# First complete version of a two-layer equivariant GNN kernel with hand-placed semaphores: node products, gather, in-tile duplicate merge, scatter-add, and layer norm

A Trainium2 kernel in raw Bass, reviewed for correctness before it was run.

## The reference

~~~python
import numpy as np
import jax
import jax.numpy as jnp
def _softmax(x, axis=-1):
    return jax.nn.softmax(x, axis=axis)
def _gelu(x):
    return jax.nn.gelu(x, approximate=True)
def _silu(x):
    return jax.nn.silu(x)
def _sigmoid(x):
    return jax.nn.sigmoid(x)
def _layernorm(x, axis=-1, eps=1e-05):
    m = jnp.mean(x, axis=axis, keepdims=True)
    v = jnp.var(x, axis=axis, keepdims=True)
    return (x - m) / jnp.sqrt(v + eps)
def _scatter_add(tgt, idx, src, axis=0):
    return tgt.at[idx].add(src)
def _segment_sum(src, seg, n):
    return jax.ops.segment_sum(src, seg, n)
kernel_name = 'mk_gnn_resnorm_d2_gnn_r8_f4b518'
def setup_inputs(seed: int=0):
    np.random.seed(seed)
    _w = jnp.asarray
    def _rec_inputs():
        import jax
        import jax.numpy as jnp
        _gk = jax.random.key(seed)
        x = -1.686e-05 + 1 * jax.random.normal(jax.random.fold_in(_gk, 1), (6250, 160), jnp.float32)
        src = jax.random.randint(jax.random.fold_in(_gk, 2), (100000,), 0, 6250, jnp.int32)
        dst = jax.random.randint(jax.random.fold_in(_gk, 3), (100000,), 0, 6250, jnp.int32)
        _o = jnp.argsort(dst, stable=True)
        src = src[_o]
        dst = dst[_o]
        edge_attr_10 = jax.random.uniform(jax.random.fold_in(_gk, 12), (100000, 10), jnp.float32, 0.0, 1)
        edge_attr_32 = 0.000196303 + 1.00016 * jax.random.normal(jax.random.fold_in(_gk, 13), (100000, 32), jnp.float32)
        edge_attr_4 = -0.000107899 + 1.00008 * jax.random.normal(jax.random.fold_in(_gk, 14), (100000, 4), jnp.float32)
        node_vec1 = -0.00915711 + 0.999674 * jax.random.normal(jax.random.fold_in(_gk, 16), (6250, 1), jnp.float32)
        return (x, src, dst, edge_attr_10, edge_attr_32, edge_attr_4, node_vec1)
    x, src, dst, edge_attr_10, edge_attr_32, edge_attr_4, node_vec1 = _rec_inputs()
    def _L0_gnn_setup():
        import jax, jax.numpy as jnp
        import numpy as np
        MUL0_N, MUL1_N = (64, 32)
        MUL0_E, MUL1_E = (8, 8)
        MUL0_H, MUL1_H = (64, 32)
        N_NODES, N_EDGES = (6250, 100000)
        D_NODE = MUL0_N + 3 * MUL1_N
        D_EDGE = MUL0_E + 3 * MUL1_E
        D_HID = MUL0_H + 3 * MUL1_H
        def _split(x, mul0, mul1):
            s = x[..., :mul0]
            v = x[..., mul0:].reshape(x.shape[0], mul1, 3)
            return (s, v)
        def fctp_messages(x, e, W1, W2, W3, W4):
            xs, xv = _split(x, MUL0_N, MUL1_N)
            es, ev = _split(e, MUL0_E, MUL1_E)
            inv_sqrt2 = 1.0 / np.sqrt(2.0)
            s1 = jnp.einsum('ea,eb,abc->ec', xs, es, W1) * (1.0 / np.sqrt(MUL0_N * MUL0_E))
            s2 = jnp.einsum('eai,ebi,abc->ec', xv, ev, W2) * (1.0 / (np.sqrt(3.0) * np.sqrt(MUL1_N * MUL1_E)))
            out_s = (s1 + s2) * inv_sqrt2
            v1 = jnp.einsum('ea,ebi,abc->eci', xs, ev, W3) * (1.0 / np.sqrt(MUL0_N * MUL1_E))
            v2 = jnp.einsum('eai,eb,abc->eci', xv, es, W4) * (1.0 / np.sqrt(MUL1_N * MUL0_E))
            out_v = (v1 + v2) * inv_sqrt2
            return jnp.concatenate([out_s, out_v.reshape(out_v.shape[0], -1)], axis=-1)
        key = jax.random.key(seed)
        ks = jax.random.split(key, 12)
        node_features = jax.random.normal(ks[0], (N_NODES, D_NODE), dtype=jnp.float32)
        edge_index = jax.random.randint(ks[1], (2, N_EDGES), 0, N_NODES, dtype=jnp.int64)
        edge_attr_tensor = jax.random.normal(ks[2], (N_EDGES, D_EDGE), dtype=jnp.float32)
        node_attr_scalar_raw = jax.random.normal(ks[3], (N_NODES, 1), dtype=jnp.float32)
        W1 = jax.random.normal(ks[4], (MUL0_N, MUL0_E, MUL0_H), dtype=jnp.float32)
        W2 = jax.random.normal(ks[5], (MUL1_N, MUL1_E, MUL0_H), dtype=jnp.float32)
        W3 = jax.random.normal(ks[6], (MUL0_N, MUL1_E, MUL1_H), dtype=jnp.float32)
        W4 = jax.random.normal(ks[7], (MUL1_N, MUL0_E, MUL1_H), dtype=jnp.float32)
        Wm = jax.random.normal(ks[8], (D_HID, D_HID), dtype=jnp.float32) / np.sqrt(D_HID)
        bm = jnp.zeros((D_HID,), dtype=jnp.float32)
        Wu = jax.random.normal(ks[9], (D_NODE + D_HID, D_NODE), dtype=jnp.float32) / np.sqrt(D_NODE + D_HID)
        bu = jnp.zeros((D_NODE,), dtype=jnp.float32)
        return {'node_features': node_features, 'edge_index': edge_index, 'edge_attr_tensor': edge_attr_tensor, 'node_attr_scalar_raw': node_attr_scalar_raw, 'W1': W1, 'W2': W2, 'W3': W3, 'W4': W4, 'Wm': Wm, 'bm': bm, 'Wu': Wu, 'bu': bu}
    _L0_gnn_all = _L0_gnn_setup()
    _L0_gnn_in = {k: v for k, v in _L0_gnn_all.items() if k in ('W1', 'W2', 'W3', 'W4', 'Wm', 'bm', 'Wu', 'bu')}
    del _L0_gnn_all
    def _L1_gnn_setup():
        import jax, jax.numpy as jnp
        import numpy as np
        N_NODES = 6250
        N_EDGES = 100000
        MUL0, MUL1 = (64, 32)
        N_BASIS, N_RADIAL = (10, 100)
        W_NUMEL = 192
        NUM_NEIGHBORS = 16.0
        INV_SQRT3 = np.float32(1.0 / np.sqrt(3.0))
        RELU_GAIN = np.float32(np.sqrt(2.0))
        FAN_L2 = np.float32(np.sqrt(MUL0 + MUL1))
        def _fctp_scalar_attr(x0, x1, a, W0, W1):
            o0 = x0 @ W0 * a * (1.0 / np.sqrt(W0.shape[0]))
            o1 = jnp.einsum('nud,uw->nwd', x1, W1) * a[..., None] * (1.0 / np.sqrt(W1.shape[0]))
            return (o0, o1)
        key = jax.random.key(seed)
        ks = jax.random.split(key, 16)
        return {'node_input': jax.random.normal(ks[0], (N_NODES, MUL0 + 3 * MUL1), jnp.float32), 'node_attr': jnp.ones((N_NODES, 1), jnp.float32), 'edge_attr': jax.random.normal(ks[1], (N_EDGES, 4), jnp.float32), 'edge_length_embedded': jax.random.uniform(ks[2], (N_EDGES, N_BASIS), dtype=jnp.float32), 'W_si0': jax.random.normal(ks[3], (MUL0, MUL0), jnp.float32), 'W_si1': jax.random.normal(ks[4], (MUL1, MUL1), jnp.float32), 'W_l1_0': jax.random.normal(ks[5], (MUL0, MUL0), jnp.float32), 'W_l1_1': jax.random.normal(ks[6], (MUL1, MUL1), jnp.float32), 'W_l2_00': jax.random.normal(ks[7], (MUL0, MUL0), jnp.float32), 'W_l2_10': jax.random.normal(ks[8], (MUL1, MUL0), jnp.float32), 'W_l2_01': jax.random.normal(ks[9], (MUL0, MUL1), jnp.float32), 'W_l2_11': jax.random.normal(ks[10], (MUL1, MUL1), jnp.float32), 'W_fc1': jax.random.normal(ks[11], (N_BASIS, N_RADIAL), jnp.float32), 'W_fc2': jax.random.normal(ks[12], (N_RADIAL, W_NUMEL), jnp.float32), 'edge_src': jax.random.randint(ks[13], (N_EDGES,), 0, N_NODES), 'edge_dst': jax.random.randint(ks[14], (N_EDGES,), 0, N_NODES)}
    _L1_gnn_all = _L1_gnn_setup()
    _L1_gnn_in = {k: v for k, v in _L1_gnn_all.items() if k in ('W_si0', 'W_si1', 'W_l1_0', 'W_l1_1', 'W_l2_00', 'W_l2_10', 'W_l2_01', 'W_l2_11', 'W_fc1', 'W_fc2')}
    del _L1_gnn_all
    return {'x': x, 'src': src, 'dst': dst, 'edge_attr_10': edge_attr_10, 'edge_attr_32': edge_attr_32, 'edge_attr_4': edge_attr_4, 'node_vec1': node_vec1, 'L0_gnn_W1': _L0_gnn_in['W1'], 'L0_gnn_W2': _L0_gnn_in['W2'], 'L0_gnn_W3': _L0_gnn_in['W3'], 'L0_gnn_W4': _L0_gnn_in['W4'], 'L0_gnn_Wm': _L0_gnn_in['Wm'], 'L0_gnn_bm': _L0_gnn_in['bm'], 'L0_gnn_Wu': _L0_gnn_in['Wu'], 'L0_gnn_bu': _L0_gnn_in['bu'], 'L1_gnn_W_si0': _L1_gnn_in['W_si0'], 'L1_gnn_W_si1': _L1_gnn_in['W_si1'], 'L1_gnn_W_l1_0': _L1_gnn_in['W_l1_0'], 'L1_gnn_W_l1_1': _L1_gnn_in['W_l1_1'], 'L1_gnn_W_l2_00': _L1_gnn_in['W_l2_00'], 'L1_gnn_W_l2_10': _L1_gnn_in['W_l2_10'], 'L1_gnn_W_l2_01': _L1_gnn_in['W_l2_01'], 'L1_gnn_W_l2_11': _L1_gnn_in['W_l2_11'], 'L1_gnn_W_fc1': _L1_gnn_in['W_fc1'], 'L1_gnn_W_fc2': _L1_gnn_in['W_fc2']}
def reference(x, src, dst, edge_attr_10, edge_attr_32, edge_attr_4, node_vec1, L0_gnn_W1, L0_gnn_W2, L0_gnn_W3, L0_gnn_W4, L0_gnn_Wm, L0_gnn_bm, L0_gnn_Wu, L0_gnn_bu, L1_gnn_W_si0, L1_gnn_W_si1, L1_gnn_W_l1_0, L1_gnn_W_l1_1, L1_gnn_W_l2_00, L1_gnn_W_l2_10, L1_gnn_W_l2_01, L1_gnn_W_l2_11, L1_gnn_W_fc1, L1_gnn_W_fc2):
    import jax
    import jax.numpy as jnp
    def _L0_gnn_ref(node_features, edge_index, edge_attr_tensor, node_attr_scalar_raw, W1, W2, W3, W4, Wm, bm, Wu, bu):
        import jax, jax.numpy as jnp
        import numpy as np
        MUL0_N, MUL1_N = (64, 32)
        MUL0_E, MUL1_E = (8, 8)
        MUL0_H, MUL1_H = (64, 32)
        N_NODES, N_EDGES = (6250, 100000)
        D_NODE = MUL0_N + 3 * MUL1_N
        D_EDGE = MUL0_E + 3 * MUL1_E
        D_HID = MUL0_H + 3 * MUL1_H
        def _split(x, mul0, mul1):
            s = x[..., :mul0]
            v = x[..., mul0:].reshape(x.shape[0], mul1, 3)
            return (s, v)
        def fctp_messages(x, e, W1, W2, W3, W4):
            xs, xv = _split(x, MUL0_N, MUL1_N)
            es, ev = _split(e, MUL0_E, MUL1_E)
            inv_sqrt2 = 1.0 / np.sqrt(2.0)
            s1 = jnp.einsum('ea,eb,abc->ec', xs, es, W1) * (1.0 / np.sqrt(MUL0_N * MUL0_E))
            s2 = jnp.einsum('eai,ebi,abc->ec', xv, ev, W2) * (1.0 / (np.sqrt(3.0) * np.sqrt(MUL1_N * MUL1_E)))
            out_s = (s1 + s2) * inv_sqrt2
            v1 = jnp.einsum('ea,ebi,abc->eci', xs, ev, W3) * (1.0 / np.sqrt(MUL0_N * MUL1_E))
            v2 = jnp.einsum('eai,eb,abc->eci', xv, es, W4) * (1.0 / np.sqrt(MUL1_N * MUL0_E))
            out_v = (v1 + v2) * inv_sqrt2
            return jnp.concatenate([out_s, out_v.reshape(out_v.shape[0], -1)], axis=-1)
        row, col = (edge_index[0], edge_index[1])
        tp = fctp_messages(node_features[col], edge_attr_tensor, W1, W2, W3, W4)
        messages = tp @ Wm + bm
        agg = jax.ops.segment_sum(messages, row, num_segments=N_NODES)
        upd = jnp.concatenate([node_features, agg], axis=-1) @ Wu + bu
        return node_features + upd
    def _L1_gnn_ref(node_input, node_attr, edge_src, edge_dst, edge_attr, edge_length_embedded, W_si0, W_si1, W_l1_0, W_l1_1, W_l2_00, W_l2_10, W_l2_01, W_l2_11, W_fc1, W_fc2):
        import jax, jax.numpy as jnp
        import numpy as np
        N_NODES = 6250
        N_EDGES = 100000
        MUL0, MUL1 = (64, 32)
        N_BASIS, N_RADIAL = (10, 100)
        W_NUMEL = 192
        NUM_NEIGHBORS = 16.0
        INV_SQRT3 = np.float32(1.0 / np.sqrt(3.0))
        RELU_GAIN = np.float32(np.sqrt(2.0))
        FAN_L2 = np.float32(np.sqrt(MUL0 + MUL1))
        def _fctp_scalar_attr(x0, x1, a, W0, W1):
            o0 = x0 @ W0 * a * (1.0 / np.sqrt(W0.shape[0]))
            o1 = jnp.einsum('nud,uw->nwd', x1, W1) * a[..., None] * (1.0 / np.sqrt(W1.shape[0]))
            return (o0, o1)
        N = node_input.shape[0]
        x0 = node_input[:, :MUL0]
        x1 = node_input[:, MUL0:].reshape(N, MUL1, 3)
        a = node_attr
        h = jax.nn.relu(edge_length_embedded @ W_fc1 * (1.0 / np.sqrt(N_BASIS))) * RELU_GAIN
        w = h @ W_fc2 * (1.0 / np.sqrt(N_RADIAL))
        w0, w1, w2, w3 = (w[:, :64], w[:, 64:128], w[:, 128:160], w[:, 160:192])
        si0, si1 = _fctp_scalar_attr(x0, x1, a, W_si0, W_si1)
        l0, l1 = _fctp_scalar_attr(x0, x1, a, W_l1_0, W_l1_1)
        y0 = l0[edge_src]
        y1 = l1[edge_src]
        e0 = edge_attr[:, :1]
        e1 = edge_attr[:, 1:4]
        m0 = w0 * y0 * e0
        m1 = (w1 * y0)[:, :, None] * e1[:, None, :]
        m2 = (w2 * e0)[:, :, None] * y1
        m3 = w3 * jnp.einsum('eud,ed->eu', y1, e1) * INV_SQRT3
        inv = np.float32(1.0 / np.sqrt(NUM_NEIGHBORS))
        s0 = jax.ops.segment_sum(m0, edge_dst, num_segments=N) * inv
        s1 = jax.ops.segment_sum(m1, edge_dst, num_segments=N) * inv
        s2 = jax.ops.segment_sum(m2, edge_dst, num_segments=N) * inv
        s3 = jax.ops.segment_sum(m3, edge_dst, num_segments=N) * inv
        o0 = (s0 @ W_l2_00 + s3 @ W_l2_10) * a / FAN_L2
        o1 = (jnp.einsum('nud,uw->nwd', s1, W_l2_01) + jnp.einsum('nud,uw->nwd', s2, W_l2_11)) * a[..., None] / FAN_L2
        out0 = si0 + 0.5 * o0
        out1 = si1 + 0.5 * o1
        return jnp.concatenate([out0, out1.reshape(N, 3 * MUL1)], axis=1)
    edge_index = jnp.stack([src, dst])
    x = _layernorm(x + _L0_gnn_ref(x, edge_index, edge_attr_32, node_vec1, L0_gnn_W1, L0_gnn_W2, L0_gnn_W3, L0_gnn_W4, L0_gnn_Wm, L0_gnn_bm, L0_gnn_Wu, L0_gnn_bu), axis=-1)
    x = _layernorm(x + _L1_gnn_ref(x, node_vec1, src, dst, edge_attr_4, edge_attr_10, L1_gnn_W_si0, L1_gnn_W_si1, L1_gnn_W_l1_0, L1_gnn_W_l1_1, L1_gnn_W_l2_00, L1_gnn_W_l2_10, L1_gnn_W_l2_01, L1_gnn_W_l2_11, L1_gnn_W_fc1, L1_gnn_W_fc2), axis=-1)
    return x
_drawn_inputs = setup_inputs
def setup_inputs(seed=0):
    import zlib
    import numpy as np
    out = dict(_drawn_inputs(seed))
    spreads = {'L0_gnn_bm': (0.0, 0.1), 'L0_gnn_bu': (0.0, 0.28)}
    factors = {}
    for name, (base, spread) in spreads.items():
        noise = np.random.default_rng([zlib.crc32(name.encode()), seed]).standard_normal(out[name].shape)
        drawn = base * np.exp(spread * noise) if base else spread * noise
        out[name] = jnp.asarray(drawn.astype(out[name].dtype))
    for name, factor in factors.items():
        out[name] = (out[name] * factor).astype(out[name].dtype)
    return out
~~~

## The kernel

A first version; none has passed the check yet.

The kernel computes both GNN layers and their residual layer norms in six phases on one core. Layer 0 precomputes a 32×160 product table per node, gathers one row per edge and contracts it with the edge attributes. It merges equal targets inside a 128-edge tile by a matmul with an equality matrix, then scatter-adds into one of four DRAM copies, sending the duplicates to private dump rows. `Wm`, `bm` and the lower half of `Wu` are folded into one matrix, and layer 1 uses the same gather, merge and scatter scheme with its radial MLP on the tensor engine. Each phase after the setup overlaps four or five engines through counters with initial credits.

~~~python
import math
from contextlib import ExitStack
from types import SimpleNamespace
import concourse.bass as bass
from concourse import mybir
F32 = mybir.dt.float32
I32 = mybir.dt.int32
ALU = mybir.AluOpType
ACT = mybir.ActivationFunctionType
AX = mybir.AxisListType
P = 128
NODES, EDGES = 6250, 100000
BLOCKS = 50
NODE_ROWS = BLOCKS * P
TILES = 784
PAD_NODE = NODES
TABLE_ROWS = NODE_ROWS + P
DUMP = NODE_ROWS
S, V, D = 64, 32, 160
NB = 32
GW = NB * D
MW = D + 1
UW = 384
COPIES = 4
EPS = 1e-5
K1 = 1.0 / math.sqrt(S * 8) / math.sqrt(2.0)
K2 = 1.0 / (math.sqrt(3.0) * math.sqrt(V * 8)) / math.sqrt(2.0)
K3 = 1.0 / math.sqrt(S * 8) / math.sqrt(2.0)
K4 = 1.0 / math.sqrt(V * 8) / math.sqrt(2.0)
class Chain:
    def __init__(self, eng, sem, base=0):
        self.eng, self.sem, self.base, self.n = eng, sem, base, 0
    def step(self, ins):
        self.n += 1
        return ins.then_inc(self.sem, 1)
    def settle(self):
        self.eng.wait_ge(self.sem, self.base + self.n)
    def link(self, ins):
        self.step(ins)
        self.settle()
def build_program(nc, t, out):
    ctx = ExitStack()
    with ctx:
        def sb(name, shape, dt=F32, where=ctx):
            return where.enter_context(nc.sbuf_tensor(name, shape, dt))
        def ps(name, shape, where=ctx):
            return where.enter_context(nc.psum_tensor(name, shape, F32))
        def sem(name, where=ctx):
            return where.enter_context(nc.semaphore(name))
        def dram(name, shape):
            return nc.dram_tensor(name, shape, F32).ap()
        products = dram("products", (NODE_ROWS, GW))
        sums0 = [dram(f"sums0_{r}", (TABLE_ROWS, MW)) for r in range(COPIES)]
        sums1 = [dram(f"sums1_{r}", (TABLE_ROWS, UW)) for r in range(COPIES)]
        y_table = dram("y_table", (NODE_ROWS, D))
        base_table = dram("base_table", (NODE_ROWS, D))
        ident = sb("ident", [P, P])
        ones = sb("ones", [P, P])
        dump_before = sb("dump_before", [P, P])
        w1 = sb("w1", [S, 512])
        w2 = sb("w2", [96, 512])
        w3 = sb("w3", [S, 256])
        w4 = sb("w4", [96, 256])
        wm_t = sb("wm_t", [P, 2, MW])
        wu_bot = sb("wu_bot", [P, 2, D])
        wu_s = sb("wu_s", [S, D])
        wu_v = sb("wu_v", [96, D])
        bu = sb("bu", [1, D])
        wmu_a = sb("wmu_a", [P, D])
        wmu_b = sb("wmu_b", [33, D])
        w_node0 = sb("w_node0", [S, 128])
        w_node1 = sb("w_node1", [V, 64])
        w_out0 = sb("w_out0", [96, S])
        w_out1 = sb("w_out1", [96, V])
        fc1 = sb("fc1", [10, 100])
        fc2 = sb("fc2", [100, 192])
        src_col = sb("src_col", [P, TILES])
        dst_col = sb("dst_col", [P, TILES])
        src_int = sb("src_int", [P, TILES], I32)
        dst_int = sb("dst_int", [P, TILES], I32)
        a_col = sb("a_col", [P, BLOCKS])
        shared = SimpleNamespace(**{k: w for k, w in locals().items() if k not in ("self", "ctx")})
        setup_phase(nc, t, shared)
        products_phase(nc, t, shared)
        layer0_edges_any_order(nc, t, shared)
        layer0_nodes(nc, t, shared)
        layer1_edges_any_order(nc, t, shared)
        layer1_nodes(nc, t, shared, out)
def setup_phase(nc, t, v):
    with ExitStack() as local:
        sb = lambda name, shape, dt=F32: v.sb(name, shape, dt, local)
        zeros = sb("zeros", [P, 51 * MW])
        psum = v.ps("setup_psum", [P, 2, 512], local)
        loaded = v.sem("setup_loaded", local)
        cleared = v.sem("setup_cleared", local)
        zeroed = v.sem("setup_zeroed", local)
        filled = v.sem("setup_filled", local)
        scaled = v.sem("setup_scaled", local)
        merged = v.sem("setup_merged", local)
        n_loads = [0]
        with nc.Block() as block:
            @block.sync
            def _(sp):
                def load(dst, src):
                    n_loads[0] += 1
                    sp.dma_start(dst, src).then_inc(loaded, 16)
                load(v.w1[:], t["w1"])
                load(v.w3[:], t["w3"])
                load(v.w_node0[:], t["w_node0"])
                load(v.w_node1[:], t["w_node1"])
                for i in range(3):
                    load(v.w2[32 * i:32 * i + 32, :], t["w2"])
                    load(v.w4[32 * i:32 * i + 32, :], t["w4"])
                load(v.wm_t[:, 0, :], t["wm_t"][0:P, :])
                load(v.wm_t[0:32, 1, :], t["wm_t"][P:D, :])
                load(v.wu_bot[:, 0, :], t["wu_bot"][0:P, :])
                load(v.wu_bot[0:32, 1, :], t["wu_bot"][P:D, :])
                load(v.wu_s[:], t["wu_top"][0:S, :])
                load(v.wu_v[:], t["wu_top"][S:D, :])
                load(v.bu[:], t["bu"])
                load(v.w_out0[:], t["w_out0"])
                load(v.w_out1[:], t["w_out1"])
                load(v.fc1[:], t["fc1"])
                load(v.fc2[:], t["fc2"])
                load(v.src_int[:], t["src_cols"])
                load(v.dst_int[:], t["dst_cols"])
                load(v.a_col[:], t["a_cols"])
                sp.wait_ge(zeroed, 1)
                for r in range(COPIES):
                    sp.dma_start(v.sums0[r].rearrange("(p a) d -> p (a d)", p=P), zeros[:]).then_inc(cleared, 16)
                    for h in range(3):
                        sp.dma_start(v.sums1[r].rearrange("(p a) d -> p (a d)", p=P)[:, h * 17 * UW:(h + 1) * 17 * UW],
                                     zeros[:, 0:17 * UW]).then_inc(cleared, 16)
                sp.wait_ge(cleared, 16 * COPIES * 4)
            @block.gpsimd
            def _(pool):
                pool.memset(v.ident[:], 0.0).then_inc(filled, 1)
                pool.memset(v.ones[:], 1.0).then_inc(filled, 1)
                pool.iota(v.dump_before[:], [[0, P]], base=DUMP, channel_multiplier=1,
                          allow_small_or_imprecise_dtypes=True).then_inc(filled, 1)
                pool.wait_ge(filled, 3)
                pool.affine_select(out=v.ident[:], in_=v.ident[:], compare_op=ALU.not_equal, fill=1.0,
                                   base=0, pattern=[[-1, P]], channel_multiplier=1).then_inc(filled, 1)
                pool.affine_select(out=v.dump_before[:], in_=v.dump_before[:], compare_op=ALU.is_gt, fill=0.0,
                                   base=0, pattern=[[-1, P]], channel_multiplier=1).then_inc(filled, 1)
            @block.vector
            def _(dve):
                dve.memset(zeros[:], 0.0).then_inc(zeroed, 1)
                dve.wait_ge(loaded, 16 * n_loads[0])
                dve.tensor_copy(v.src_col[:], v.src_int[:])
                dve.tensor_copy(v.dst_col[:], v.dst_int[:])
                weights = vars(v)
                for name, k in (("w1", K1), ("w2", K2), ("w3", K3), ("w4", K4),
                                ("w_node0", 1.0 / math.sqrt(S)), ("w_node1", 1.0 / math.sqrt(V)),
                                ("w_out0", 0.125 / math.sqrt(96.0)), ("w_out1", 0.125 / math.sqrt(96.0)),
                                ("fc1", math.sqrt(2.0 / 10.0)), ("fc2", 0.1)):
                    dve.tensor_scalar(weights[name][:], weights[name][:], k, None, ALU.mult).then_inc(scaled, 1)
                dve.wait_ge(scaled, 10)
                dve.tensor_scalar(v.fc2[:, 160:192], v.fc2[:, 160:192], 1.0 / math.sqrt(3.0), None, ALU.mult)
                dve.wait_ge(merged, 1)
                dve.tensor_copy(v.wmu_a[:], psum[:, 0, 0:D])
                dve.tensor_copy(v.wmu_b[:], psum[0:33, 1, 0:D])
            @block.tensor
            def _(pe):
                pe.wait_ge(loaded, 16 * n_loads[0])
                for m, (m0, m1) in enumerate(((0, P), (P, MW))):
                    pe.matmul(psum[0:m1 - m0, m, 0:D], v.wm_t[:, 0, m0:m1], v.wu_bot[:, 0, :], start=True, stop=False)
                    last = pe.matmul(psum[0:m1 - m0, m, 0:D], v.wm_t[0:32, 1, m0:m1], v.wu_bot[0:32, 1, :],
                                     start=False, stop=True)
                last.then_inc(merged, 1)
def products_phase(nc, t, v):
    with ExitStack() as local:
        xs = [v.sb(f"xs{k}", [S, P], F32, local) for k in range(2)]
        xv = [v.sb(f"xv{k}", [96, P], F32, local) for k in range(2)]
        g = [v.sb(f"g{k}", [P, NB, D], F32, local) for k in range(2)]
        bank = [v.ps(f"g_bank{k}", [P, 512], local) for k in range(8)]
        x_in = [v.sem(f"x_in{k}", local) for k in range(2)]
        banks_full = v.sem("banks_full", local)
        act_done = v.sem("act_done", local)
        dve_done = v.sem("dve_done", local)
        blank = v.sem("blank", local)
        g_free = v.sem("g_free", local)
        g_out = [v.sem(f"g_out{k}", local) for k in range(2)]
        with nc.Block() as block:
            @block.gpsimd
            def _(pool):
                for k in range(2):
                    pool.memset(g[k][:], 0.0).then_inc(blank, 1)
            @block.sync
            def _(sp):
                sp.wait_ge(blank, 2)
                sp.sem_inc(g_free, 2)
                with sp.Fori(0, BLOCKS // 2) as i:
                    for k in range(2):
                        b = i * 2 + k
                        sp.wait_ge(banks_full, b + 1)
                        sp.dma_start(xs[k][:], t["x_t"][0:S, bass.ds(b * P, P)]).then_inc(x_in[k], 16)
                        sp.dma_start(xv[k][:], t["x_t"][S:D, bass.ds(b * P, P)]).then_inc(x_in[k], 16)
                    for k in range(2):
                        b = i * 2 + k
                        sp.wait_ge(act_done, b + 2)
                        sp.wait_ge(dve_done, b + 2)
                        sp.dma_start(v.products[bass.ds(b * P, P), :], g[k][:].rearrange("p b d -> p (b d)")).then_inc(g_out[k], 16)
                        sp.wait_ge(g_out[k], i * 16 + 16)
                        sp.sem_inc(g_free, 1)
            @block.tensor
            def _(pe):
                pe.sem_inc(banks_full, 2)
                with pe.Fori(0, BLOCKS // 2) as i:
                    for k in range(2):
                        b = i * 2 + k
                        pe.wait_ge(x_in[k], i * 32 + 32)
                        pe.wait_ge(act_done, b + 1)
                        pe.wait_ge(dve_done, b + 1)
                        pe.matmul(bank[0][:], xs[k][:], v.w1[:], start=True, stop=True)
                        for c in range(3):
                            lo, hi = 32 * c, 32 * c + 32
                            pe.matmul(bank[1 + c][:], xv[k][lo:hi, :], v.w2[lo:hi, :], start=True, stop=True)
                            pe.matmul(bank[4 + c][:, 0:256], xv[k][lo:hi, :], v.w4[lo:hi, :], start=True, stop=True)
                        pe.matmul(bank[7][:, 0:256], xs[k][:], v.w3[:], start=True, stop=True).then_inc(banks_full, 1)
            @block.scalar
            def _(act):
                act.sem_inc(act_done, 1)
                with act.Fori(0, BLOCKS // 2) as i:
                    for k in range(2):
                        b = i * 2 + k
                        act.wait_ge(g_free, b + 1)
                        act.wait_ge(banks_full, b + 3)
                        for q in range(3):
                            last = act.copy(g[k][:, 8 * q:8 * q + 8, 0:S], bank[q][:].rearrange("p (b c) -> p b c", c=S))
                        last.then_inc(act_done, 1)
            @block.vector
            def _(dve):
                dve.sem_inc(dve_done, 1)
                with dve.Fori(0, BLOCKS // 2) as i:
                    for k in range(2):
                        b = i * 2 + k
                        dve.wait_ge(g_free, b + 1)
                        dve.wait_ge(banks_full, b + 3)
                        dve.tensor_copy(g[k][:, 24:32, 0:S], bank[3][:].rearrange("p (b c) -> p b c", c=S))
                        for c in range(3):
                            dve.tensor_copy(g[k][:, 0:8, S + 32 * c:S + 32 * c + 32],
                                            bank[4 + c][:, 0:256].rearrange("p (b c) -> p b c", c=V))
                        for c in range(3):
                            last = dve.tensor_copy(g[k][:, 8 + 8 * c:16 + 8 * c, S + 32 * c:S + 32 * c + 32],
                                                   bank[7][:, 0:256].rearrange("p (b c) -> p b c", c=V))
                        last.then_inc(dve_done, 1)
def layer0_edges_any_order(nc, t, v):
    with ExitStack() as local:
        U = COPIES
        rows = [v.sb(f"rows{k}", [P, NB, D], F32, local) for k in range(2)]
        e = v.sb("e", [P, U, NB], F32, local)
        targets = v.sb("targets", [P, U, P], I32, local)
        same = v.sb("same", [P, U, P], F32, local)
        scratch = v.sb("scratch", [P, U, P], F32, local)
        dup = v.sb("dup", [P, U], F32, local)
        msg = v.sb("msg", [P, U, MW], F32, local)
        total = v.sb("total", [P, U, MW], F32, local)
        source_idx = [v.sb(f"source_idx{k}", [P, 1], I32, local) for k in range(U)]
        target_idx = [v.sb(f"target_idx{k}", [P, 1], I32, local) for k in range(U)]
        summed = [v.ps(f"summed{k}", [P, 512], local) for k in range(U)]
        edges_in = [v.sem(f"edges_in{k}", local) for k in range(U)]
        rows_in = [v.sem(f"rows_in{k}", local) for k in range(U)]
        scattered = [v.sem(f"scattered{k}", local) for k in range(U)]
        idx_ready = v.sem("idx_ready", local)
        prepared = v.sem("prepared", local)
        messages = v.sem("messages", local)
        sums_ready = v.sem("sums_ready", local)
        totals = v.sem("totals", local)
        scatter_done = v.sem("scatter_done", local)
        passed = v.sem("passed", local)
        ones_set = v.sem("ones_set", local)
        STEPS = 5
        with nc.Block() as block:
            @block.sync
            def _(sp):
                with sp.Fori(0, TILES // U) as i:
                    for k in range(U):
                        tile = i * U + k
                        sp.wait_ge(sums_ready, tile + 1)
                        sp.dma_start(e[:, k, :], t["e32_cols"][:, bass.ds(tile, 1), :].rearrange("p a b -> p (a b)")).then_inc(edges_in[k], 16)
                        sp.dma_start(targets[:, k, :], t["src_rows"][bass.ds(tile, 1), :].broadcast_to([P, P])).then_inc(edges_in[k], 16)
            @block.gpsimd
            def _(pool):
                pool.sem_inc(scatter_done, U)
                def gather(i, k):
                    tile = i * U + k
                    pool.wait_ge(messages, tile + 1)
                    pool.wait_ge(idx_ready, tile + 1)
                    pool.sem_inc(passed, 1)
                    pool.indirect_dma_start(rows[k % 2][:].rearrange("p b d -> p (b d)"), None, v.products[:, :],
                                            bass.IndirectOffsetOnAxis(source_idx[k][:, 0:1], 0)).then_inc(rows_in[k], 16)
                def scatter(i, k):
                    tile = i * U + k
                    pool.wait_ge(totals, tile + 1)
                    pool.sem_inc(passed, 1)
                    pool.indirect_dma_start(v.sums0[k][:, :], bass.IndirectOffsetOnAxis(target_idx[k][:, 0:1], 0),
                                            total[:, k, :], None, compute_op=ALU.add).then_inc(scattered[k], 16)
                    pool.wait_ge(scattered[k], i * 16 + 16)
                    pool.sem_inc(scatter_done, 1)
                with pool.Fori(0, TILES // U) as i:
                    for k in range(U):
                        gather(i, k)
                        if k:
                            scatter(i, k - 1)
                    scatter(i, U - 1)
            @block.vector
            def _(dve):
                dve.memset(msg[:, :, D:MW], 1.0).then_inc(ones_set, 1)
                dve.wait_ge(ones_set, 1)
                dve.sem_inc(messages, 2)
                with dve.Fori(0, TILES // U) as i:
                    for k in range(U):
                        tile = i * U + k
                        chain = Chain(dve, prepared, tile * STEPS)
                        dve.wait_ge(scatter_done, tile + 1)
                        dve.tensor_copy(source_idx[k][:], v.dst_int[:, bass.ds(tile, 1)]).then_inc(idx_ready, 1)
                        dve.wait_ge(edges_in[k], i * 32 + 32)
                        chain.link(dve.tensor_scalar(same[:, k, :], targets[:, k, :], v.src_col[:, bass.ds(tile, 1)], None, ALU.is_equal))
                        chain.link(dve.tensor_tensor(scratch[:, k, :], same[:, k, :], v.dump_before[:], ALU.mult))
                        chain.link(dve.tensor_reduce(dup[:, k:k + 1], scratch[:, k, :], AX.X, ALU.max))
                        chain.step(dve.tensor_tensor(target_idx[k][:], dup[:, k:k + 1], v.src_col[:, bass.ds(tile, 1)], ALU.max))
                        dve.wait_ge(rows_in[k], i * 16 + 16)
                        chain.link(dve.tensor_tensor(rows[k % 2][:], rows[k % 2][:],
                                                     e[:, k, :].unsqueeze(2).broadcast_to([P, NB, D]), ALU.mult))
                        assert chain.n == STEPS
                        dve.tensor_reduce(msg[:, k, 0:D], rows[k % 2][:].rearrange("p b c -> p c b"), AX.X, ALU.add).then_inc(messages, 1)
            @block.tensor
            def _(pe):
                pe.sem_inc(sums_ready, U)
                with pe.Fori(0, TILES // U) as i:
                    for k in range(U):
                        tile = i * U + k
                        pe.wait_ge(messages, tile + 3)
                        pe.matmul(summed[k][:, 0:MW], same[:, k, :], msg[:, k, :], start=True, stop=True).then_inc(sums_ready, 1)
            @block.scalar
            def _(act):
                with act.Fori(0, TILES // U) as i:
                    for k in range(U):
                        tile = i * U + k
                        act.wait_ge(scatter_done, tile + 1)
                        act.wait_ge(sums_ready, tile + 5)
                        act.copy(total[:, k, :], summed[k][:, 0:MW]).then_inc(totals, 1)
def normalise(dve, act_wait, chain, raw, stats, outs, signal, passed):
    chain.link(dve.bn_stats(stats[:, 0:6], raw))
    dve.sem_inc(passed, 1)
    chain.link(dve.bn_aggr(stats[:, 6:8], stats[:, 0:6]))
    dve.tensor_scalar_add(stats[:, 8:9], stats[:, 7:8], EPS).then_inc(signal, 1)
    act_wait()
    chain.link(dve.reciprocal(stats[:, 10:11], stats[:, 9:10]))
    for out_view, in_view in outs:
        chain.step(dve.tensor_scalar(out_view, in_view, stats[:, 6:7], stats[:, 10:11], ALU.subtract, ALU.mult))
    chain.settle()
def layer0_nodes(nc, t, v):
    with ExitStack() as local:
        sb = lambda name, shape: [v.sb(f"{name}{k}", shape, F32, local) for k in range(2)]
        x, xs, xv = sb("n_x", [P, D]), sb("n_xs", [S, P]), sb("n_xv", [96, P])
        sums = sb("n_sums", [P, COPIES, MW])
        at_a, at_b = sb("at_a", [P, P]), sb("at_b", [33, P])
        raw, stats, xn, xn_parts = sb("raw", [P, D]), sb("stats", [P, 12]), sb("xn", [P, D]), sb("xn_parts", [P, D])
        xn_s, xn_v = sb("xn_s", [S, P]), sb("xn_v", [V, 3, P])
        y, own = sb("y", [P, D]), sb("own", [P, D])
        p_sums = [v.ps(f"p_sums{k}", [P, 2, P], local) for k in range(2)]
        p_h = [v.ps(f"p_h{k}", [P, D], local) for k in range(2)]
        p_xn = [v.ps(f"p_xn{k}", [S, 4, P], local) for k in range(2)]
        p_out = [v.ps(f"p_out{k}", [P, 320], local) for k in range(2)]
        loads = [v.sem(f"n_loads{k}", local) for k in range(2)]
        stores = [v.sem(f"n_stores{k}", local) for k in range(2)]
        stored = v.sem("n_stored", local)
        pe_steps = v.sem("n_pe_steps", local)
        act_steps = v.sem("n_act_steps", local)
        dve_chain = v.sem("n_dve_chain", local)
        var_ready = v.sem("n_var_ready", local)
        passed = v.sem("n_passed", local)
        xn_ready = v.sem("n_xn_ready", local)
        outs_ready = v.sem("n_outs_ready", local)
        STEPS = 6
        LOADS = 3 + COPIES
        with nc.Block() as block:
            @block.sync
            def _(sp):
                sp.sem_inc(stored, 2)
                with sp.Fori(0, BLOCKS // 2) as i:
                    for k in range(2):
                        at = bass.ds((i * 2 + k) * P, P)
                        sp.wait_ge(stored, i * 2 + k + 1)
                        sp.dma_start(x[k][:], t["x"][at, :]).then_inc(loads[k], 16)
                        sp.dma_start(xs[k][:], t["x_t"][0:S, at]).then_inc(loads[k], 16)
                        sp.dma_start(xv[k][:], t["x_t"][S:D, at]).then_inc(loads[k], 16)
                        for r in range(COPIES):
                            sp.dma_start(sums[k][:, r, :], v.sums0[r][at, :]).then_inc(loads[k], 16)
                    for k in range(2):
                        at = bass.ds((i * 2 + k) * P, P)
                        sp.wait_ge(outs_ready, i * 2 + k + 1)
                        sp.dma_start(v.y_table[at, :], y[k][:]).then_inc(stores[k], 16)
                        sp.dma_start(v.base_table[at, :], own[k][:]).then_inc(stores[k], 16)
                        sp.wait_ge(stores[k], i * 32 + 32)
                        sp.sem_inc(stored, 1)
            @block.tensor
            def _(pe):
                with pe.Fori(0, BLOCKS // 2) as i:
                    for k in range(2):
                        b = i * 2 + k
                        pe.wait_ge(loads[k], i * 16 * LOADS + 16 * LOADS)
                        for r in range(COPIES):
                            pe.matmul(p_sums[k][:, 0, :], sums[k][:, r, 0:P], v.ident[:], start=(r == 0), stop=(r == COPIES - 1))
                        for r in range(COPIES):
                            last = pe.matmul(p_sums[k][0:33, 1, :], sums[k][:, r, P:MW], v.ident[:], start=(r == 0), stop=(r == COPIES - 1))
                        last.then_inc(pe_steps, 1)
                        pe.matmul(p_h[k][:], xs[k][:], v.wu_s[:], start=True, stop=False)
                        pe.matmul(p_h[k][:], xv[k][:], v.wu_v[:], start=False, stop=False)
                        pe.matmul(p_h[k][:], v.ones[0:1, :], v.bu[:], start=False, stop=False)
                        pe.wait_ge(act_steps, b * 3 + 1)
                        pe.matmul(p_h[k][:], at_a[k][:], v.wmu_a[:], start=False, stop=False)
                        pe.matmul(p_h[k][:], at_b[k][:], v.wmu_b[:], start=False, stop=True).then_inc(pe_steps, 1)
                        pe.wait_ge(xn_ready, b + 1)
                        pe.sem_inc(passed, 1)
                        pe.transpose(p_xn[k][0:S, 0, :], xn_parts[k][:, 0:S], v.ident[:])
                        for c in range(3):
                            last = pe.transpose(p_xn[k][0:V, 1 + c, :], xn_parts[k][:, S + 32 * c:S + 32 * c + 32], v.ident[:])
                        last.then_inc(pe_steps, 1)
                        pe.wait_ge(act_steps, b * 3 + 3)
                        pe.matmul(p_out[k][:, 0:128], xn_s[k][:], v.w_node0[:], start=True, stop=True)
                        for c in range(3):
                            last = pe.matmul(p_out[k][:, 128 + 64 * c:192 + 64 * c], xn_v[k][:, c, :], v.w_node1[:], start=True, stop=True)
                        last.then_inc(pe_steps, 1)
            @block.scalar
            def _(act):
                with act.Fori(0, BLOCKS // 2) as i:
                    for k in range(2):
                        b = i * 2 + k
                        act.wait_ge(pe_steps, b * 4 + 1)
                        act.copy(at_a[k][:], p_sums[k][:, 0, :])
                        act.copy(at_b[k][:], p_sums[k][0:33, 1, :]).then_inc(act_steps, 1)
                        act.wait_ge(var_ready, b + 1)
                        act.activation(stats[k][:, 9:10], stats[k][:, 8:9], ACT.Sqrt).then_inc(act_steps, 1)
                        act.wait_ge(pe_steps, b * 4 + 3)
                        act.copy(xn_s[k][:], p_xn[k][0:S, 0, :])
                        act.copy(xn_v[k][:], p_xn[k][0:V, 1:4, :]).then_inc(act_steps, 1)
            @block.vector
            def _(dve):
                with dve.Fori(0, BLOCKS // 2) as i:
                    for k in range(2):
                        b = i * 2 + k
                        a = v.a_col[:, bass.ds(b, 1)]
                        chain = Chain(dve, dve_chain, b * STEPS)
                        dve.wait_ge(pe_steps, b * 4 + 2)
                        chain.link(dve.scalar_tensor_tensor(raw[k][:], x[k][:], 2.0, p_h[k][:], ALU.mult, ALU.add))
                        normalise(dve, lambda: dve.wait_ge(act_steps, b * 3 + 2), chain, raw[k][:], stats[k],
                                  [(xn_parts[k][:, 0:S], raw[k][:, 0:S]),
                                   (xn_parts[k][:, S:D].rearrange("p (i c) -> p i c", i=3),
                                    raw[k][:, S:D].rearrange("p (c i) -> p i c", i=3))], var_ready, passed)
                        dve.sem_inc(xn_ready, 1)
                        dve.wait_ge(pe_steps, b * 4 + 4)
                        parts = p_out[k][:, 128:320].rearrange("p (i w) -> p i w", i=3)
                        dve.tensor_scalar(y[k][:, 0:S], p_out[k][:, 0:S], a, None, ALU.mult)
                        dve.tensor_scalar(y[k][:, S:D].rearrange("p (i c) -> p i c", i=3), parts[:, :, 0:V], a, None, ALU.mult)
                        dve.scalar_tensor_tensor(own[k][:, 0:S], p_out[k][:, S:128], a, xn_parts[k][:, 0:S], ALU.mult, ALU.add)
                        dve.scalar_tensor_tensor(own[k][:, S:D].rearrange("p (c i) -> p i c", i=3), parts[:, :, V:64], a,
                                                 xn_parts[k][:, S:D].rearrange("p (i c) -> p i c", i=3), ALU.mult, ALU.add).then_inc(outs_ready, 1)
                        assert chain.n == STEPS, chain.n
def layer1_edges_any_order(nc, t, v):
    with ExitStack() as local:
        U = COPIES
        y = v.sb("e_y", [P, U, D], F32, local)
        lengths = v.sb("lengths", [10, U, P], F32, local)
        attr = v.sb("attr", [P, U, 4], F32, local)
        targets = v.sb("e_targets", [P, U, P], I32, local)
        same = v.sb("e_same", [P, U, P], F32, local)
        scratch = v.sb("e_scratch", [P, U, P], F32, local)
        dup = v.sb("e_dup", [P, U], F32, local)
        hidden = v.sb("hidden", [100, U, P], F32, local)
        prod = v.sb("prod", [P, U, 2, S], F32, local)
        w2e = v.sb("w2e", [P, U, V], F32, local)
        dot = v.sb("dot", [P, U, 3, V], F32, local)
        msg = v.sb("e_msg", [P, U, 4, 96], F32, local)
        total = v.sb("e_total", [P, U, UW], F32, local)
        source_idx = [v.sb(f"e_source_idx{k}", [P, 1], I32, local) for k in range(U)]
        target_idx = [v.sb(f"e_target_idx{k}", [P, 1], I32, local) for k in range(U)]
        p_hid = [v.ps(f"p_hid{k}", [P, 512], local) for k in range(2)]
        p_w = [v.ps(f"p_w{k}", [P, 512], local) for k in range(2)]
        p_sum = [v.ps(f"p_sum{k}", [P, 512], local) for k in range(4)]
        edges_in = [v.sem(f"e_edges_in{k}", local) for k in range(U)]
        rows_in = [v.sem(f"e_rows_in{k}", local) for k in range(U)]
        scattered = [v.sem(f"e_scattered{k}", local) for k in range(U)]
        idx_ready = v.sem("e_idx_ready", local)
        dve_chain = v.sem("e_dve_chain", local)
        act_chain = v.sem("e_act_chain", local)
        hidden_psum = v.sem("e_hidden_psum", local)
        hidden_ready = v.sem("e_hidden_ready", local)
        weights_psum = v.sem("e_weights_psum", local)
        prod_ready = v.sem("e_prod_ready", local)
        dve_part = v.sem("e_dve_part", local)
        act_part = v.sem("e_act_part", local)
        sums_ready = v.sem("e_sums_ready", local)
        totals = v.sem("e_totals", local)
        scatter_done = v.sem("e_scatter_done", local)
        passed = v.sem("e_passed", local)
        STEPS = 9
        with nc.Block() as block:
            @block.sync
            def _(sp):
                with sp.Fori(0, TILES // U) as i:
                    for k in range(U):
                        tile = i * U + k
                        sp.wait_ge(sums_ready, tile + 1)
                        sp.dma_start(attr[:, k, :], t["e4_cols"][:, bass.ds(tile, 1), :].rearrange("p a b -> p (a b)")).then_inc(edges_in[k], 16)
                        sp.dma_start(lengths[:, k, :], t["e10_t"][:, bass.ds(tile * P, P)]).then_inc(edges_in[k], 16)
                        sp.dma_start(targets[:, k, :], t["dst_rows"][bass.ds(tile, 1), :].broadcast_to([P, P])).then_inc(edges_in[k], 16)
            @block.gpsimd
            def _(pool):
                pool.sem_inc(scatter_done, U)
                def gather(i, k):
                    pool.wait_ge(sums_ready, i * U + k + 1)
                    pool.wait_ge(idx_ready, i * U + k + 1)
                    pool.sem_inc(passed, 1)
                    pool.indirect_dma_start(y[:, k, :], None, v.y_table[:, :],
                                            bass.IndirectOffsetOnAxis(source_idx[k][:, 0:1], 0)).then_inc(rows_in[k], 16)
                def scatter(i, k):
                    pool.wait_ge(totals, i * U + k + 1)
                    pool.sem_inc(passed, 1)
                    pool.indirect_dma_start(v.sums1[k][:, :], bass.IndirectOffsetOnAxis(target_idx[k][:, 0:1], 0),
                                            total[:, k, :], None, compute_op=ALU.add).then_inc(scattered[k], 16)
                def landed(i, k):
                    pool.wait_ge(scattered[k], i * 16 + 16)
                    pool.sem_inc(scatter_done, 1)
                with pool.Fori(0, TILES // U) as i:
                    for k in range(U):
                        gather(i, k)
                        if k > 0:
                            scatter(i, k - 1)
                        if k > 1:
                            landed(i, k - 2)
                    scatter(i, U - 1)
                    landed(i, U - 2)
                    landed(i, U - 1)
            @block.vector
            def _(dve):
                dve.sem_inc(dve_part, 2)
                with dve.Fori(0, TILES // U) as i:
                    for k in range(U):
                        tile = i * U + k
                        chain = Chain(dve, dve_chain, tile * STEPS)
                        dve.wait_ge(scatter_done, tile + 1)
                        dve.tensor_copy(source_idx[k][:], v.src_int[:, bass.ds(tile, 1)]).then_inc(idx_ready, 1)
                        dve.wait_ge(edges_in[k], i * 48 + 48)
                        dve.wait_ge(sums_ready, tile + 1)
                        chain.link(dve.tensor_scalar(same[:, k, :], targets[:, k, :], v.dst_col[:, bass.ds(tile, 1)], None, ALU.is_equal))
                        chain.link(dve.tensor_tensor(scratch[:, k, :], same[:, k, :], v.dump_before[:], ALU.mult))
                        chain.link(dve.tensor_reduce(dup[:, k:k + 1], scratch[:, k, :], AX.X, ALU.max))
                        chain.step(dve.tensor_tensor(target_idx[k][:], dup[:, k:k + 1], v.dst_col[:, bass.ds(tile, 1)], ALU.max))
                        dve.wait_ge(rows_in[k], i * 16 + 16)
                        dve.wait_ge(weights_psum, tile + 1)
                        w = p_w[k % 2]
                        y1 = y[:, k, S:D].rearrange("p (i c) -> p i c", i=3)
                        e0 = attr[:, k, 0:1]
                        dve.tensor_tensor(prod[:, k, :, :], w[:, 0:128].rearrange("p (g c) -> p g c", g=2),
                                          y[:, k, 0:S].unsqueeze(1).broadcast_to([P, 2, S]), ALU.mult).then_inc(prod_ready, 1)
                        chain.step(dve.tensor_scalar(w2e[:, k, :], w[:, 128:160], e0, None, ALU.mult))
                        chain.link(dve.tensor_scalar(dot[:, k, 0, :], y1[:, 0, :], attr[:, k, 1:2], None, ALU.mult))
                        chain.step(dve.tensor_tensor(msg[:, k, 1:4, S:96], y1, w2e[:, k, :].unsqueeze(1).broadcast_to([P, 3, V]), ALU.mult))
                        chain.link(dve.scalar_tensor_tensor(dot[:, k, 1, :], y1[:, 1, :], attr[:, k, 2:3], dot[:, k, 0, :], ALU.mult, ALU.add))
                        chain.link(dve.scalar_tensor_tensor(dot[:, k, 2, :], y1[:, 2, :], attr[:, k, 3:4], dot[:, k, 1, :], ALU.mult, ALU.add))
                        dve.tensor_tensor(msg[:, k, 0, S:96], dot[:, k, 2, :], w[:, 160:192], ALU.mult).then_inc(dve_part, 1)
                        assert chain.n == STEPS, chain.n
            @block.tensor
            def _(pe):
                pe.sem_inc(sums_ready, U)
                def radial(i, k):
                    tile = i * U + k
                    pe.wait_ge(edges_in[k], i * 48 + 48)
                    pe.matmul(p_hid[k % 2][0:100, 0:P], v.fc1[:], lengths[:, k, :], start=True, stop=True).then_inc(hidden_psum, 1)
                    pe.wait_ge(hidden_ready, tile + 1)
                    pe.wait_ge(dve_part, tile + 1)
                    pe.matmul(p_w[k % 2][:, 0:192], hidden[:, k, :], v.fc2[:], start=True, stop=True).then_inc(weights_psum, 1)
                with pe.Fori(0, TILES // U) as i:
                    for k in range(U):
                        tile = i * U + k
                        radial(i, k)
                        pe.wait_ge(act_part, tile + 1)
                        pe.wait_ge(dve_part, tile + 3)
                        pe.matmul(p_sum[k][:, 0:UW], same[:, k, :], msg[:, k, :, :].rearrange("p g c -> p (g c)"), start=True, stop=True).then_inc(sums_ready, 1)
            @block.scalar
            def _(act):
                with act.Fori(0, TILES // U) as i:
                    for k in range(U):
                        tile = i * U + k
                        act.wait_ge(hidden_psum, tile + 1)
                        act.activation(hidden[:, k, :], p_hid[k % 2][0:100, 0:P], ACT.Relu).then_inc(hidden_ready, 1)
                        act.wait_ge(prod_ready, tile + 1)
                        act.activation(msg[:, k, 0, 0:S], prod[:, k, 0, :], ACT.Copy, scale=attr[:, k, 0:1])
                        for c in range(3):
                            last = act.activation(msg[:, k, 1 + c, 0:S], prod[:, k, 1, :], ACT.Copy, scale=attr[:, k, 1 + c:2 + c])
                        last.then_inc(act_part, 1)
                        act.wait_ge(scatter_done, tile + 1)
                        act.wait_ge(sums_ready, tile + 5)
                        act.copy(total[:, k, :], p_sum[k][:, 0:UW]).then_inc(totals, 1)
def layer1_nodes(nc, t, v, out):
    with ExitStack() as local:
        sb = lambda name, shape: [v.sb(f"{name}{k}", shape, F32, local) for k in range(2)]
        own, sums, sums_t = sb("f_own", [P, D]), sb("f_sums", [P, COPIES, UW]), sb("f_sums_t", [96, 512])
        raw, stats, res = sb("f_raw", [P, D]), sb("f_stats", [P, 12]), sb("f_res", [P, D])
        p_t = [v.ps(f"f_p_t{k}", [P, 512], local) for k in range(2)]
        p_o = [v.ps(f"f_p_o{k}", [P, D], local) for k in range(2)]
        loads = [v.sem(f"f_loads{k}", local) for k in range(2)]
        stores = [v.sem(f"f_stores{k}", local) for k in range(2)]
        stored = v.sem("f_stored", local)
        pe_steps = v.sem("f_pe_steps", local)
        act_steps = v.sem("f_act_steps", local)
        dve_chain = v.sem("f_dve_chain", local)
        var_ready = v.sem("f_var_ready", local)
        passed = v.sem("f_passed", local)
        res_ready = v.sem("f_res_ready", local)
        STEPS = 6
        LOADS = 1 + COPIES
        FULL = NODES // P
        with nc.Block() as block:
            def blocks(eng, body):
                with eng.Fori(0, FULL // 2) as i:
                    body(i, (0, 1))
                body(FULL // 2, (0,))
            @block.sync
            def _(sp):
                sp.sem_inc(stored, 2)
                def body(i, ks):
                    for k in ks:
                        at = bass.ds((i * 2 + k) * P, P)
                        sp.wait_ge(stored, i * 2 + k + 1)
                        sp.dma_start(own[k][:], v.base_table[at, :]).then_inc(loads[k], 16)
                        for r in range(COPIES):
                            sp.dma_start(sums[k][:, r, :], v.sums1[r][at, :]).then_inc(loads[k], 16)
                    for k in ks:
                        sp.wait_ge(res_ready, i * 2 + k + 1)
                        rows = P if len(ks) == 2 else NODES - FULL * P
                        sp.dma_start(out[bass.ds((i * 2 + k) * P, rows), :], res[k][0:rows, :]).then_inc(stores[k], 16)
                        sp.wait_ge(stores[k], i * 16 + 16)
                        sp.sem_inc(stored, 1)
                blocks(sp, body)
            @block.tensor
            def _(pe):
                def body(i, ks):
                    for k in ks:
                        b = i * 2 + k
                        pe.wait_ge(loads[k], i * 16 * LOADS + 16 * LOADS)
                        for g in range(4):
                            for r in range(COPIES):
                                last = pe.matmul(p_t[k][0:96, P * g:P * g + P], sums[k][:, r, 96 * g:96 * g + 96], v.ident[:],
                                                 start=(r == 0), stop=(r == COPIES - 1))
                        last.then_inc(pe_steps, 1)
                        pe.wait_ge(act_steps, b * 2 + 1)
                        pe.matmul(p_o[k][:, 0:S], sums_t[k][:, 0:P], v.w_out0[:], start=True, stop=True)
                        for c in range(3):
                            last = pe.matmul(p_o[k][:, S + 32 * c:S + 32 * c + 32], sums_t[k][:, P * (c + 1):P * (c + 2)], v.w_out1[:],
                                             start=True, stop=True)
                        last.then_inc(pe_steps, 1)
                blocks(pe, body)
            @block.scalar
            def _(act):
                def body(i, ks):
                    for k in ks:
                        b = i * 2 + k
                        act.wait_ge(pe_steps, b * 2 + 1)
                        act.copy(sums_t[k][:], p_t[k][0:96, :]).then_inc(act_steps, 1)
                        act.wait_ge(var_ready, b + 1)
                        act.activation(stats[k][:, 9:10], stats[k][:, 8:9], ACT.Sqrt).then_inc(act_steps, 1)
                blocks(act, body)
            @block.vector
            def _(dve):
                def body(i, ks):
                    for k in ks:
                        b = i * 2 + k
                        a = v.a_col[:, bass.ds(b, 1)]
                        chain = Chain(dve, dve_chain, b * STEPS)
                        dve.wait_ge(pe_steps, b * 2 + 2)
                        chain.step(dve.scalar_tensor_tensor(raw[k][:, 0:S], p_o[k][:, 0:S], a, own[k][:, 0:S], ALU.mult, ALU.add))
                        chain.link(dve.scalar_tensor_tensor(raw[k][:, S:D].rearrange("p (c i) -> p i c", i=3),
                                                            p_o[k][:, S:D].rearrange("p (i c) -> p i c", i=3), a,
                                                            own[k][:, S:D].rearrange("p (c i) -> p i c", i=3), ALU.mult, ALU.add))
                        normalise(dve, lambda: dve.wait_ge(act_steps, b * 2 + 2), chain, raw[k][:], stats[k],
                                  [(res[k][:], raw[k][:])], var_ready, passed)
                        dve.sem_inc(res_ready, 1)
                        assert chain.n == STEPS, chain.n
                blocks(dve, body)
def kernel(**inputs):
    import numpy as np
    import concourse.bacc as bacc
    from concourse.bass_utils import run_bass_kernel_spmd
    a = {k: np.ascontiguousarray(w) for k, w in inputs.items()}
    def padded(w, rows, fill=0):
        p = np.full((rows,) + w.shape[1:], fill, w.dtype)
        p[:w.shape[0]] = w
        return p
    def parts_first(w):
        return np.concatenate([w[:S], w[S:].reshape(V, 3, -1).transpose(1, 0, 2).reshape(96, -1)])
    EP = TILES * P
    x = padded(a["x"], NODE_ROWS)
    src, dst = padded(a["src"], EP, PAD_NODE), padded(a["dst"], EP, PAD_NODE)
    e32 = padded(a["edge_attr_32"], EP)
    e32 = np.concatenate([e32[:, :8], e32[:, 8:].reshape(EP, 8, 3).transpose(0, 2, 1).reshape(EP, 24)], axis=1)
    w1, w2, w3, w4 = (a[f"L0_gnn_W{n}"] for n in (1, 2, 3, 4))
    arrays = {
        "x": x,
        "x_t": parts_first(np.ascontiguousarray(x.T)),
        "src_rows": src.reshape(TILES, P), "dst_rows": dst.reshape(TILES, P),
        "src_cols": src.reshape(TILES, P).T, "dst_cols": dst.reshape(TILES, P).T,
        "e32_cols": e32.reshape(TILES, P, NB).transpose(1, 0, 2),
        "e4_cols": padded(a["edge_attr_4"], EP).reshape(TILES, P, 4).transpose(1, 0, 2),
        "e10_t": padded(a["edge_attr_10"], EP).T,
        "a_cols": padded(a["node_vec1"], NODE_ROWS).reshape(BLOCKS, P).T,
        "w1": w1.reshape(S, 512), "w2": w2.reshape(V, 512), "w3": w3.reshape(S, 256), "w4": w4.reshape(V, 256),
        "wm_t": np.concatenate([parts_first(a["L0_gnn_Wm"]), a["L0_gnn_bm"].reshape(1, D)]).T,
        "wu_top": parts_first(a["L0_gnn_Wu"][:D]), "wu_bot": a["L0_gnn_Wu"][D:], "bu": a["L0_gnn_bu"].reshape(1, D),
        "w_node0": np.concatenate([a["L1_gnn_W_l1_0"], a["L1_gnn_W_si0"]], axis=1),
        "w_node1": np.concatenate([a["L1_gnn_W_l1_1"], a["L1_gnn_W_si1"]], axis=1),
        "w_out0": np.concatenate([a["L1_gnn_W_l2_00"], a["L1_gnn_W_l2_10"]]),
        "w_out1": np.concatenate([a["L1_gnn_W_l2_01"], a["L1_gnn_W_l2_11"]]),
        "fc1": a["L1_gnn_W_fc1"], "fc2": a["L1_gnn_W_fc2"],
    }
    arrays = {f"in_{k}": np.ascontiguousarray(w) for k, w in arrays.items()}
    nc = bacc.Bacc("TRN2", target_bir_lowering=False, num_devices=1)
    t = {k[3:]: nc.dram_tensor(k, w.shape, mybir.dt.from_np(w.dtype), kind="ExternalInput").ap() for k, w in arrays.items()}
    out = nc.dram_tensor("out_0", (NODES, D), F32, kind="ExternalOutput").ap()
    build_program(nc, t, out)
    return run_bass_kernel_spmd(nc, [arrays], core_ids=[0]).results[0]["out_0"]
~~~

## The check

The check is the build for the chip, then a run in the instruction-level simulator with its race detector on. The run must end, and the outputs must be finite and agree with the reference within bounds. The ways it can end:

A. it passes
B. a data race: two accesses to the same memory (SBUF, PSUM or DRAM) that nothing orders, a PSUM bank conflict among them
C. a semaphore race: a wait that different increments can meet, or an increment or clear that is not ordered with a wait and can change what the wait sees
D. deadlock or hang: instructions wait on each other for ever, whether the build finds the cycle, the simulator stops, or the run times out
E. NaN or inf turns up in an output or on the way
F. wrong values: finite, but they differ from the reference by more than the check allows
G. a read of memory that was never written or still holds another tile's data, or an access out of bounds
H. the build refuses the kernel: no space, an operand or instruction that the hardware rules do not allow, or a check of the builder such as low-precision accumulation
I. the chip stops the program with an error

## The review, before the run

**Layer 0 edges.** The credits are `scatter_done`=4, `messages`=2 and `sums_ready`=4.
- The gather of tile t waits `messages >= t+1`, so tile t-2 has been reduced. That tile was the last user of `rows[k % 2]`.
- The vector engine waits `scatter_done >= t+1`, so the scatter of t-4 has landed. This frees `target_idx[k]` and `source_idx[k]`, and transitively `same`, `msg` and `summed[k]`.
- The tensor engine waits `messages >= t+3`, which is 2 + (t+1). The scalar engine waits `sums_ready >= t+5`, which is 4 + (t+1).
- `edges_in[k]` rises by 32 per trip and is awaited in full. Its next transfers wait for the matmul of t-4.
- The chain counts 5 against `STEPS = 5`. `target_idx` is written at step 4 and covered by the settle at 5, before the scatter can see `totals`.

**Layer 1 edges.** `edges_in` rises by 48 per trip.
- The credit of 2 on `dve_part` protects `p_w[k % 2]`: t+1 means t-2 is done.
- `p_hid[k % 2]` is protected by the `hidden_ready` wait of t-2.
- The chain counts 9.
- Up to three scatters are in flight, each on its own `sums1[k]` and `scattered[k]`. `landed` runs in tile order, so `scatter_done` counts tiles correctly.
- A tile needs only scatters from the previous trip, all of which land before that trip ends. No cycle exists among the five engines.

**Products.** With credit 2 in `banks_full`, `xs[k]` is reloaded only after block b-2. All eight banks are held until both `act_done` and `dve_done` reach b+1. `g[k]` is blanked before `g_free` is granted, and scalar and vector writes are disjoint.

**Node phases.** `pe_steps` counts 4 then 2 per block, and `act_steps` counts 3 then 2. Loads are 7×16 then 5×16, and chains count 6 in both. Slot reuse goes through `stored`, which follows the completed store. The tail block (i=24, k=0) stores 106 rows, and its waits continue the same formulas.

**PSUM written-bits.** `p_sums` puts two groups in one bank, and `p_t` puts four. Each group finishes before the next `start=True`. The Trainium skill ("PSUM — Partial Sum Buffer") says such a start clears bits and not data, so finished sums survive.

**Same-engine hazards.** In the loops, every vector read of a value just written passes through `link` or `settle`, `scratch`, `dup`, `dot`, `w2e` and `stats` among them. The skill ("VectorE: DVE Perf Modes") requires this.

**Indices.** `dump_before` is 6400+p for p>j, so targets within one scatter are unique and at most 6527, inside 6528 rows. Padding edges use row 6250, which exists in both tables. fp32 holds these indices exactly.

**Unwritten memory.** The sums tables are zeroed over 51×128 rows: one transfer per layer 0 copy, three per layer 1 copy, 256 counts awaited. `g` and all of `msg` are written, including the ones column. `y_table` and `base_table` cover all 6400 rows.

**Numerics.**
- K1 to K4, 0.125/√96, √(2/10), 0.1 and the extra 1/√3 match the reference.
- The (i, c) order agrees among `x_t`, `wm_t`, `wu_top`, `y` and `p_o`. `own` and `raw` return to (c, i).
- Layer 0 gathers by dst and adds by src. Layer 1 does the reverse.
- Padded rows normalise a finite bias vector, so no NaN arises.

**Least trusted place.** `layer0_nodes` declares `p_sums`, `p_h` and `p_out` smaller than a bank. With a bank each, the eight tensors fill PSUM exactly. Packed tightly, `p_xn0` would start at byte 3328 and cross the 4096 boundary, and neighbours would share banks across engines. The exact count of eight suggests bank-sized allocation.

A second doubt is the scalar operands addressed by the loop register, such as `v.src_col[:, bass.ds(tile, 1)]` and `a`, which a builder could refuse. Phases also rely on the block exit to drain engines and on their semaphores starting at zero.

Chances: A 0.57, B 0.11, C 0.05, D 0.05, E 0.02, F 0.05, G 0.02, H 0.11, I 0.02.

Forecast: A.

## The result

The version passed the check.

## Why

The only run shown is the passing one. No earlier try and no run with a part removed is shown, so the slips below are derived from the code and are not run.

**Accumulating scatters.** Two things keep the sums whole.
- Inside a tile, `dump_before` holds 6400+p where p > j. `ALU.max` then sends every repeat of a target to its own dump row, and the first occurrence keeps the node row. The matmul with `same` gives each row the full sum of its target.
- Between tiles, slot k always adds into `v.sums0[k]` or `v.sums1[k]`. With credit 4, `dve.wait_ge(scatter_done, tile + 1)` means tile t-4 has landed before tile t builds its indices.

A single shared table would let layer 1's scatters of neighbouring tiles overlap on one row. Without the dump rows, one DMA would name the same row several times, which breaks the rule that its indices be unique, even though each repeat carries the same full sum.

**Layer 0 gather buffers.** Four slots share two `rows` buffers. `pool.wait_ge(messages, tile + 1)`, with credit 2, means tile t-2 has been reduced, and it was the buffer's last user. A credit of 3 would make this wait promise only tile t-3. The gather would then rest on `idx_ready`, whose copy for tile t the vector engine issues after the reduce of tile t-2.

**PSUM.**
- Within each phase, each PSUM tensor has one reading engine. In the products phase the scalar engine reads banks 0 to 2 and the vector engine banks 3 to 7. In layer 0 nodes the scalar engine reads `p_sums` and `p_xn`, and the vector engine reads `p_h` and `p_out`.
- Refilling waits for the reader: `pe.wait_ge(dve_part, tile + 1)` protects `p_w[k % 2]`, and `act_done` and `dve_done` protect the product banks.
- The products matmuls on partitions 32c write `bank[1 + c]` and `bank[4 + c]`, so different row strips never share a bank in a block.
- The groups that share `p_sums` or `p_t` finish one after another, so a later `start=True` touches only finished sums.

**Setup.** The wait `16 * n_loads[0]` takes its number from a Python list that the sync section fills. There are 24 loads, so the wait must be 384. Had the consumer sections been traced first, the count would be 0 and the weights would be read before arrival.

**Vector chains.** In the loops, values reused soon after being written pass through `link` or `settle`. The totals are 5, 6, 9 and 6 steps, and asserts hold them to `STEPS`, so the base, `tile * STEPS` or `b * STEPS`, stays right on every trip.

**Values.** The constants and the (i, c) reordering agree from the host arrays to the outputs. The ones column counts edges, so `bm` is added once per edge.

**Not settled.** The pass does not print PSUM addresses. That the six short tensors of `layer0_nodes` (`p_sums`, `p_h` and `p_out`, two of each) do not share banks harmfully is inferred from the pass. Nothing waits on `passed`, and whether its increments matter is not shown. The numerical margin is not shown either.

## On a chip

The simulator pass does not show real timing, or the semaphore and PSUM state left by an earlier kernel; no chip run is shown. By the code, every accumulation group opens with `start=True`, which by the skill page on PSUM makes leftover written-bits harmless. Several places signal only on the last of a run of instructions, as in `last.then_inc(dve_done, 1)`, and so rely on in-order completion within an engine.

## The review in hindsight

The forecast was right. The step that decided it was turning each initial credit into a tile distance: `messages` to t-2, `scatter_done` to t-4, `dve_part` to t-2. Each distance was then matched to the last user of the slot. Checking that targets within one scatter are unique closed the other large risk.

One statement is wrong. The review says that in layer 1 "Up to three scatters are in flight". In the pool's order, scatter 0 and scatter 1 are issued, then `landed(i, k - 2)` waits for 0 before scatter 2 is issued. Scatters 2 and 3 follow the same pattern, so at most two overlap. Nothing depends on it, because each has its own table and semaphore.

One place was not examined: the setup wait on `16 * n_loads[0]`, which is correct only because the sync section is traced before the vector and tensor sections. The doubt over PSUM packing and the doubt over loop-register scalar operands were reasonable; the check raised neither, though the PSUM layout itself is not shown.

## What to carry to other kernels

Where slots are guarded by counters with initial credits, turn each wait into "tile t minus how many" and match that distance to the last user of the slot, not to the number of semaphores. For accumulating scatters, prove that the indices in one DMA are unique and that every earlier DMA on the same table has landed, as the skill page on DMA requires. When a wait count is gathered while the program is traced, check which section is traced first.
